# A change to a kernel

A Trainium2 kernel in raw Bass. Each change is traced through the code before it is run; then its result is given, and at the end why.

## The inputs

From the reference program:

~~~python
kernel_name = 'mk_flamingo_gated_d1_seqx_r4_ec1fc5'
~~~

The reference program's inputs, by name, type and shape:

~~~text
x: float32 [32, 256, 256]
ctx_1024: float32 [32, 77, 256]
g_xattn: float32 [1]
g_ffn: float32 [1]
L0_xattn_ln_g: float32 [256]
L0_xattn_ln_b: float32 [256]
L0_xattn_w_in: float32 [1024, 256]
L0_xattn_wp_w1: float32 [128, 256]
L0_xattn_wp_b1: float32 [128]
L0_xattn_wp_ln_g: float32 [128]
L0_xattn_wp_ln_b: float32 [128]
L0_xattn_wp_w2: float32 [3, 128]
L0_xattn_wp_b2: float32 [3]
L0_xattn_w_out: float32 [256, 1024]
L0_xattn_b_out: float32 [256]
L0_ffn_Wq: float32 [256, 256]
L0_ffn_Wk: float32 [256, 256]
L0_ffn_Wv: float32 [256, 256]
L0_ffn_Wo: float32 [256, 256]
L0_ffn_Wff: float32 [256, 256]
~~~

## The kernel

This version passes the check below. Parts that the changes do not touch are left out, as marked.

~~~python
import concourse.bass as bass
from concourse import mybir
from contextlib import ExitStack
F32 = mybir.dt.float32
F16 = mybir.dt.float16
ALU = mybir.AluOpType
ACT = mybir.ActivationFunctionType
AX = mybir.AxisListType
P = 128
NB, NQ, DIM = 32, 256, 256
MK = 77
H, DH = 8, 128
FH, FD = 16, 16
KT = DIM // P
HD = H * DH
ROWS = NB * NQ
NT = ROWS // P
NPAIR = NB // 2
PR = 2 * NQ
PT = PR // P
PM = 2 * MK
HM = H * MK
HT = -(-HM // P)
CROWS = NB * MK
XT, NG = 8, 4
CSTEP = CROWS // NG
CG = -(-CSTEP // P)
START = 2
EPS = 1e-5
# ... lines 30 to 32 left out
ALL = slice(None)
WS, FV, MS, VS = 64.0, 8.0, 64.0, 16.0
HEAD_PARTS = [(0, 3), (3, 6), (6, 8)]
HM_TILES = [(0, 1), (2, 3), (4,)]
HM_ROWS = [min(P, HM - P * t) for t in range(HT)]
# ... lines 38 to 44 left out
def build(nc, x, ctx_in, g_x, g_f, ln_g, ln_b, w_in, w_inT, w1T, b1, wln_g, wln_b, w2T, b2, w_outT, b_out,
# ... lines 46 to 54 left out
    with ExitStack() as keep:
        def sb(name, shape, dt=F32):
            return keep.enter_context(nc.sbuf_tensor(name, shape, dt))
        def pair(name, shape):
            return {half: sb(name + half, shape, F16) for half in "hl"}
        w = {
            "wT": pair("wT", [P, KT, HD]), "wN": pair("wN", [P, H, DIM]), "woutT": pair("woutT", [P, H, DIM]),
            "wq": pair("wq", [P, KT, DIM]), "wk": pair("wk", [P, KT, DIM]), "wv": pair("wv", [P, KT, DIM]),
            "wof": pair("wof", [P, KT, 2 * DIM]), "ident": sb("ident", [P, P]),
            "gcol": sb("gcol", [P, KT]), "bcol": sb("bcol", [P, KT]),
            "tg": sb("tg", [P, 2]), "cvec": sb("cvec", [P, H]), "wwv": sb("wwv", [P, H]),
            "stats": sb("stats", [P, NT, 2]), "zcT": pair("zcT", [P, KT, CROWS]),
            "mhalf": sb("mhalf", [P, PT * H]), "phalf": sb("phalf", [P, H]), "xin": sb("xin", [P, PT, DIM]),
            "x_ready": keep.enter_context(nc.semaphore("x_ready")), "kr": pair("kr", [P, 2 * DIM]),
            "kr_stored": keep.enter_context(nc.semaphore("kr_stored")),
# ... lines 70 to 74 left out
def setup_phase(nc, ctx, w, a):
    x_rows, c_rows = a["x_rows"], a["c_rows"]
    rk_rows, kr_rows, fixed_rows = a["rk_rows"], a["kr_rows"], a["fixed_rows"]
    def sb(name, shape, dt=F32):
        return ctx.enter_context(nc.sbuf_tensor(name, shape, dt))
    def ps(name, shape):
        return ctx.enter_context(nc.psum_tensor(name, shape, F32))
    def sem(name):
        return ctx.enter_context(nc.semaphore(name))
    full = {
        "wT": sb("s_wT", [P, KT, HD]), "wN": sb("s_wN", [P, H, DIM]), "woutT": sb("s_woutT", [P, H, DIM]),
        "wq": sb("s_wq", [P, KT, DIM]), "wk": sb("s_wk", [P, KT, DIM]), "wv": sb("s_wv", [P, KT, DIM]),
        "wo": sb("s_wo", [P, KT, DIM]),
    }
# ... lines 89 to 103 left out
    ones = sb("s_ones", [P, P])
# ... lines 105 to 107 left out
    w1T_sb, w2T_sb = sb("s_w1T", [P, 2, DH]), sb("s_w2T", [DH, 3])
    rows8 = sb("s_rows8", [H, 3, DH])
    b2row = sb("s_b2", [H, 3])
    gram = sb("s_gram", [P, KT, DIM])
    zs, zg = sb("s_zs", [P, KT]), sb("s_zg", [P, KT])
    sums = sb("s_sums", [P, KT, 2])
    spread = sb("s_spread", [P, KT, P])
    bu = sb("s_bu", [P, KT, DIM])
    wmean = sb("s_wmean", [P, KT * H])
    wcT = sb("s_wcT", [P, KT, HD])
    fcs = sb("s_fcs", [P, H])
    dec = sb("s_dec", [P, H])
    fe = sb("s_fe", [P, 2, H])
    h1, h1s, h1v = sb("s_h1", [H, DH]), sb("s_h1s", [H, 6]), sb("s_h1v", [H, 4])
    h1T = sb("s_h1T", [DH, H])
    lg = sb("s_lg", [H, 8])
    dgw = sb("s_dgw", [H, 3, H])
    mix = sb("s_mix", [P, 3, H])
# ... lines 126 to 128 left out
    with ExitStack() as looped:
        def in_loop(name, shape):
            return looped.enter_context(nc.sbuf_tensor(name, shape, F32))
        xin, xa = in_loop("s_xin", [P, 2, XT, DIM]), in_loop("s_xa", [P, 2, XT, DIM + 4])
        cin, cTf = in_loop("s_cin", [P, CG, DIM]), in_loop("s_cTf", [P, 2, KT, P])
    hm = sb("s_hm", [P, KT, HD])
    kz, krs = sb("s_kz", [P, 2, DIM]), sb("s_krs", [P, 2, DIM + 1])
# ... lines 136 to 141 stand in the diff
    early, loaded = sem("s_early"), sem("s_loaded")
    x_loaded, c_loaded = [sem("s_xl0"), sem("s_xl1")], sem("s_cl")
    xvar_ready, xr_ready, xnm_ready = sem("s_xvr"), sem("s_xrr"), sem("s_xnr")
    z_ready, grammed, hm_ready = sem("s_zr"), sem("s_grammed"), sem("s_hmr")
    c_var, c_rstd, cnm_ready, cz_ready = sem("s_cvr"), sem("s_crr"), sem("s_cnr"), sem("s_czr")
    ct_turned, ct_full, ct_ready, zc_kept = sem("s_ctt"), sem("s_ctf"), sem("s_ctr"), sem("s_zck")
    f_ready, f_used, ksq_ready, rk_ready = sem("s_fr"), sem("s_fu"), sem("s_ksq"), sem("s_rk")
    kst_ready, kT_ready, kT_stored = sem("s_kstr"), sem("s_kTr"), sem("s_kTs")
    consts, step, turns = sem("s_consts"), sem("s_step"), sem("s_turns")
    pe_step, act_step, pool_step = sem("s_pe"), sem("s_act"), sem("s_pool")
# ... lines 152 to 163 stand in the diff
            def sp_wait(ready, value):
                sp.wait_ge(ready, value)
                sp.sem_inc(turns, 1)
# ... lines 167 to 175 left out
            def keep_c(i):
                sp_wait(ct_ready, i * CG + CG + START)
# ... lines 178 to 286 left out
        def _(dve):
            done = [0]
            def link(ins):
                done[0] += 1
                ins.then_inc(step, 1)
                dve.wait_ge(step, done[0])
            def tail_link(name, ins):
                link(ins)
                assert done[0] == DVE_TAIL[name]
# ... lines 296 to 316 left out
                nc.vector.tensor_copy(w["stats"][:, bass.ds((i * 2 + half) * XT, XT), 0], xmv[:, half, :, 0])
# ... lines 318 to 321 left out
                nc.vector.tensor_copy(w["stats"][:, bass.ds((i * 2 + half) * XT, XT), 1], xrs[:, half, :])
# ... lines 323 to 371 left out
            link(nc.vector.tensor_reduce(wmean[:], full["wT"][:].rearrange("p k (h d) -> p (k h) d", d=DH), AX.X, ALU.add))
            nc.vector.tensor_scalar(wmean[:], wmean[:], -1.0 / DH, None, ALU.mult).then_inc(wmean_ready, 1)
            dve.wait_ge(wT_half, 1)
            nc.vector.scalar_tensor_tensor(w["wT"]["l"][:], full["wT"][:], WS, w["wT"]["h"][:],
                                           ALU.mult, ALU.subtract).then_inc(wT_split, 1)
# ... lines 377 to 390 left out
            dve.wait_ge(kst_ready, NG)
# ... lines 392 to 396 left out
            dve.wait_ge(ct_full, NG * CG + START)
            nc.vector.tensor_reduce(sums[:, :, 1], csums[:].rearrange("p n k -> p k n"), AX.X, ALU.add)
            def split_rest(n):
                name = LATER[n]
# ... lines 401 to 406 stand in the diff
            link(nc.vector.tensor_tensor(zg[:], zs[:], w["gcol"][:], ALU.mult))
            link(nc.vector.scalar_tensor_tensor(sums[:, :, 0], w["bcol"][:], float(ROWS), zg[:], ALU.mult, ALU.add))
# ... lines 409 to 412 left out
            for k, cols in enumerate(upper):
                last = nc.vector.tensor_tensor(gram[:, k, cols], gram_ps[k][:, cols], g_bc[:, cols], ALU.mult)
            tail_link("gramg", last)
            for k, cols in enumerate(upper):
# ... lines 417 to 422 stand in the diff
            link(last)
            for k, cols in enumerate(upper):
# ... lines 425 to 462 stand in the diff
                last = nc.vector.scalar_tensor_tensor(kz[:, n, :], b_bc[:], krs[:, n, DIM:DIM + 1], kz[:, n, :],
                                                      ALU.mult, ALU.add)
# ... lines 465 to 478 stand in the diff
            for j in range(3):
# ... lines 480 to 507 stand in the diff
                act.wait_ge(cnm_ready, i + 1)
                for t in range(CG):
                    last = nc.scalar.activation(cz[:, bass.ds(i * CG + t, 1), 0:DIM], cin[:, t:t + 1, :], ACT.Identity,
                                                scale=crs[:, t:t + 1], bias=cnm[:, t:t + 1])
                last.then_inc(cz_ready, 1)
            def tiles(i):
                def turned(t):
                    at, seen = CPOS[t]
                    act.wait_ge(ct_turned, i * CG + t + 1 + START)
                    if t == 0:
                        act.wait_ge(zc_kept, i * 32 + START)
# ... lines 519 to 546 left out
            for k in range(KT):
                for h in range(H):
                    heads = slice(h * DH, (h + 1) * DH)
                    last = nc.scalar.activation(wcT[:, k, heads], full["wT"][:, k, heads], ACT.Identity,
                                                bias=wmean[:, k * H + h:k * H + h + 1])
            last.then_inc(wc_ready, 1)
            act.wait_ge(loaded, 16 * N_LOADS)
            nc.scalar.activation(w["tg"][:], gates[:], ACT.Tanh).then_inc(act_step, 1)
            act.wait_ge(act_step, 1)
            nc.scalar.activation(tgw[:], w["tg"][:, 0:1], ACT.Copy, scale=WS).then_inc(act_step, 1)
            for name in LATER:
                if name == "woutT":
                    act.wait_ge(act_step, 2)
# ... lines 560 to 571 stand in the diff
                nc.scalar.activation(hm[:, k, :].rearrange("p (c n) -> p c n", n=512), f_ps[:, 2 * k:2 * k + 2, :],
                                     ACT.Copy).then_inc(hm_ready, 1)
            keep_keys(1)
            rows = kstT[:].rearrange("h (i n) -> h i n", n=CSTEP)
            for n in range(NG // 2):
                act.wait_ge(pe_step, PE_TAIL[f"turned{n}"])
                steps = slice(2 * n, 2 * n + 2)
                nc.scalar.activation(rows[:, steps, 0:512], f_ps[0:2 * H, steps, :], ACT.Copy).then_inc(kT_ready, 1)
            act.wait_ge(step, DVE_TAIL["lmax"])
            nc.scalar.activation(lg[:, 5:8], lg[:, 0:3], ACT.Exp, bias=lg[:, 3:4],
                                 accum_out=lg[:, 4:5]).then_inc(act_step, 1)
            act.wait_ge(pe_step, PE_TAIL["kzT"])
            nc.scalar.activation(kzT["h"][:].rearrange("p k n -> p (k n)"), f_ps[:, 0, :], ACT.Copy).then_inc(kr_act, 1)
            act.wait_ge(kr_pe, 1)
            nc.scalar.activation(ku["h"][:].rearrange("p h b -> p (h b)"), f_ps[:, 1, 0:NB * H], ACT.Copy,
                                 scale=1.0 / WS).then_inc(kr_act, 1)
# ... lines 588 to 598 left out
        def _(pe):
# ... lines 600 to 641 left out
            def reached(name, last):
                passed[0] += 1
                assert passed[0] == PE_TAIL[name]
                last.then_inc(pe_step, 1)
# ... lines 646 to 653 stand in the diff
                                            wff_sb[:, k, :], start=(k == 0), stop=(k == KT - 1))
            reached("wof", last)
            pe.wait_ge(step, DVE_TAIL["spread"])
# ... lines 657 to 671 stand in the diff
                reached(f"keys{n}", last)
# ... lines 673 to 684 stand in the diff
                for k in range(KT):
                    if m == 0 and k == 1:
                        pe.wait_ge(step, DVE_TAIL["lower"])
                    for c in range(2):
# ... lines 689 to 695 stand in the diff
                pe.wait_ge(hm_ready, n + 1)
                for i in (2 * n, 2 * n + 1):
                    for t in range(CG - 1):
                        last = turn_stats(f_ps[0:2 * H, i, t * P:(t + 1) * P], i, t)
                reached(f"turned{n}", last)
            def correlate(a):
                for h in range(4 * a, 4 * a + 4):
                    for k in range(KT):
                        last = nc.tensor.matmul(gram_ps[a][:, (h % 4) * DH:(h % 4 + 1) * DH],
                                                wcT[:, k, h * DH:(h + 1) * DH], hm[:, k, h * DH:(h + 1) * DH],
                                                start=(k == 0), stop=(k == KT - 1))
# ... lines 707 to 723 stand in the diff
                for n in range(2):
# ... lines 725 to 735 stand in the diff
                    rows = {half: kzT[half][:, k, :].rearrange("p (b h) -> p b h", h=H) for half in "hl"}
# ... lines 737 to 746 stand in the diff
            for n, (x, y) in enumerate(("hh", "hl", "lh")):
                if n == 1:
                    pe.wait_ge(kr_dve, 4)
                for c in range(2):
                    for j in range(4):
# ... lines 752 to 765 stand in the diff
    nc.tensor.matmul(out, a["h"][at], b["l"][bt], start=False, stop=False)
    return nc.tensor.matmul(out, a["l"][at], b["h"][bt], start=False, stop=last)
def moments(nc, link, k0, st, ft, scale=1.0):
    half = DH // 2
# ... lines 770 to 792 left out
WORK = 3
# ... lines 794 to 796 left out
SCORES = 4 * GROUPS
# ... lines 798 to 809 left out
q1.o E2 X27 q2.o q3 zz0 zz0.h q3.o S14 S15 zz1 q4 zz1.h M28 X28 zz0.l M29 zz1.l M30 X29 q4.o X30 q5 M31 pq0 pq0.h q6
q5.o X31 L2 pk0 pq0.l R6 pk0.h R7 pq1 P6 P7 q6.o E3 q7 pk0.l pq1.h L3 O2 pq1.l O2. O3 q7.o pk1 parts0 back0 qs1 V0 O3.
G4 pk1.h F1 pk1.l V3 F2 V0.h parts1 V0.l S0 G4.h F3 M0 qpow M1 G0 V3.h G4.l X0 V3.l S1 back2 F4 G3 qs2 back1 G0.h G3.h
# ... lines 813 to 828 stand in the diff
pv1.v V2.h M7 V5 R0 M8 X6 V5.h P0 G2.l M9 V5.l sqe1 X7 V4 V2.l S5 rk X8 R1 X9 d0 M10 V4.h S6 X10 M11 d0.o X11 m0.h M12
P1 X12 V4.l S7 d1 M13 R2 d2 E0 M14 L0 X13 X14 M15 S8 d1.o X15 m1.h wq m0.l M16 m1.l d2.o P2 M17 d3 S9 R3 X16 X17 d3.o
d4 vt0 M18 P3 M19 m2.h vt1 m3.h m2.l d5 d4.o X18 X19 S10 S11 m3.l E1 m4.h d5.o M20 M21 M22 X20 m4.l ldy M23 m5.h m5.l
# ... lines 832 to 836 left out
+X16 +X17 +M18 +P3 +M19 +S10 +M20 +X18 +X19 +M21 +S11 +R4 +X20 +E1 +M22 +L1 +X21 +S12 +M23 +P4 +X22 +X23 +M24 +S13
+X24 +M25 +R5 +X25 +M26 +P5 +X26 +M27 +X27 +S14 +M28 +S15 +X28 +E2 +M29 +O0 +X29 +M30 +X30 +M31 +X31 +L2 +O1 +res +R6
# ... lines 839 to 844 stand in the diff
def late(step):
    return step[0] in "SMXRPELOF" or step == "out"
def lead(step):
    if step in MOVED:
        return MOVED[step]
    if late(step):
        return 2
    return 0 if step.split(".")[0].rstrip("0123456789") in ("z", "zT", "fk", "q", "ldx") else 1
def plain(token):
    return token.lstrip("+")
# ... lines 855 to 866 left out
def main_phase(nc, ctx, w, x_rows, out_rows, rk_rows, kr_rows, sq_rows, fixed_rows, parts):
    def sb(name, shape, dt=F32):
        return ctx.enter_context(nc.sbuf_tensor(name, shape, dt))
    def ps(name, shape):
        return ctx.enter_context(nc.psum_tensor(name, shape, F32))
    def sem(name):
# ... lines 873 to 887 stand in the diff
    l2v, l2r = sb("l2v", [P, PT]), sb("l2r", [P, PT])
    qk = {a: pair(a, [P, 2, PR]) for a in "qk"}
# ... lines 890 to 893 left out
    nm, sums = sb("nm", [P, 2 * SCORES]), sb("sums", [P, 2 * SCORES])
# ... lines 895 to 899 left out
    filled, drained = [sem(f"filled{s}") for s in range(WORK)], [sem(f"drained{s}") for s in range(WORK)]
    init, rk_in, kr_in, x_ready = sem("init"), sem("rk_in"), sem("kr_in"), w["x_ready"]
    vt_in, krc_ready = [sem("vt_first"), sem("vt_second")], sem("krc_ready")
    rk_turned, rk_kept, rkc_ready, const_in = sem("rk_turned"), sem("rk_kept"), sem("rkc_ready"), sem("const_in")
    sq_stored, sq_in, wq_in, m_ready = sem("sq_stored"), [sem("sq_first"), sem("sq_rest")], sem("wq_in"), sem("m_ready")
    z_ready = sem("z_ready")
    qsq_ready, rq_ready, wqr_ready, sq_ready = sem("qsq"), sem("rq_ready"), sem("wqr_ready"), sem("sq_ready")
    v2_ready, r2_ready, zz_ready = sem("v2_ready"), sem("r2_ready"), sem("zz_ready")
    hi_ready = [sem("hi_first"), sem("hi_second"), sem("hi_third")]
# ... lines 909 to 915 left out
    xT_ready, ot_half, st_ready = sem("xT_ready"), sem("ot_half"), sem("st_ready")
# ... lines 917 to 925 left out
        last = {}
# ... lines 927 to 976 left out
    def run(eng, a_part, b_part, passed=None):
        def part_of(s, pair):
            (b_part if late(s) else a_part)(s, pair)
        def short_turns(first, order):
            waiting = [[(first + n, s) for n in range(2) for s in CHUNKS[slot::WORK]] for slot in range(WORK)]
            def pass_over(slot, upto=None):
# ... lines 983 to 992 stand in the diff
                    slot = A_INDEX[s] % WORK
                    pass_over(slot, (t, s))
                    waiting[slot].pop(0)
# ... lines 996 to 1003 left out
    with nc.Block() as block:
        @block.sync
# ... lines 1006 to 1011 stand in the diff
            sp.sem_inc(ot_done, OT_CREDIT)
            def sp_wait(ready, value):
                sp.wait_ge(ready, value)
                sp.sem_inc(turns, 1)
            def sp_wait_drained(pair, *names):
                if none_before(pair):
                    return
                for s, name in latest(names):
                    sp_wait(drained[s], uses(name, pair) + 1)
            def sp_wait_filled(pair, *names):
                if none_before(pair):
                    return
                for s, name in latest(names):
                    sp_wait(filled[s], uses(name, pair) + 1)
# ... lines 1026 to 1106 left out
        def _(pe):
            ident = w["ident"]
            def a_part(e, a):
# ... lines 1110 to 1174 left out
                elif kind in ("pq", "pk"):
                    wait_drained(pe, a, "zz0", "zz1")
# ... lines 1177 to 1179 left out
                elif kind == "pv":
                    wait_drained(pe, a, "zz0", "zz1")
                    for r in range(2):
                        for k in range(KT):
                            last = products(nc, bk[:, r * DIM:(r + 1) * DIM],
# ... lines 1185 to 1191 stand in the diff
            def b_part(step, b):
                if step == "out":
                    return
# ... lines 1195 to 1197 left out
                if kind == "S":
                    (b2, t, k), i = unit(n // 2), n % 2
                    if n % 4 == 0:
                        pe.wait_ge(stack_in[n // 4], b * 32 + 32 + START)
# ... lines 1202 to 1237 left out
        def _(act):
            def a_part(e, a):
# ... lines 1240 to 1250 left out
                elif e == "a0" and part == "v":
                    wait_filled(act, a, e)
                    act.wait_ge(sq_stored, a * 16)
                    nc.scalar.activation(sqT[:], bank(e)[0:H, :], ACT.Copy, scale=MS).then_inc(sqT_ready, 1)
                elif e == "a0" and part == "h":
                    wait_filled(act, a, e)
                    act.wait_ge(wq_in, a * 32)
                    nc.scalar.activation(wqT["h"][AUX:AUX + H, :], bank(e)[AUX:AUX + H, :], ACT.Copy,
                                         scale=MS).then_inc(hi_ready[lead("a0.h")], 1)
                elif part == "h":
# ... lines 1261 to 1266 left out
                        act.wait_ge(parts_stored[int(e[-1])], a * 64)
                    if e[0] == "V":
# ... lines 1269 to 1275 stand in the diff
                        nc.scalar.activation(rk_all[0:KR_ROW, HT - 1, :], pvb[0:KR_ROW, 0, P:P + NB], ACT.Copy,
                                             scale=WS * WS / FV).then_inc(rk_kept, 1)
                elif e[:-1] == "pv" and part == "v":
                    c = int(e[-1])
                    wait_filled(act, a, e)
                    act.wait_ge(vs_ready, a * GROUPS + START)
                    drain(nc.scalar.activation(v[:, 2 * c:2 * c + 2, :], bank(e)[:, :].rearrange("p (t o) -> p t o", o=DIM),
                                               ACT.Copy, scale=VS / WS), e)
            def b_part(step, b):
# ... lines 1285 to 1287 left out
                if kind == "X":
# ... lines 1289 to 1292 left out
                    for jj in range(2):
                        nc.scalar.activation(prob[:, g % PG, e, j + jj, :], sc[n % SC][:, jj * NQ:(jj + 1) * NQ], ACT.Exp,
                                             bias=nm[:, u + jj:u + jj + 1],
# ... lines 1296 to 1360 left out
                def link(k, ins):
                    ins.then_inc(a_step, 1)
                    dve.wait_ge(a_step, a * A_STEPS + k)
# ... lines 1364 to 1370 left out
                    nc.vector.tensor_copy(st4[:], w["stats"][:, bass.ds(a * PT, PT), :]).then_inc(st_ready, 1)
# ... lines 1372 to 1458 left out
                def link(k, ins):
                    ins.then_inc(b_step, 1)
                    dve.wait_ge(b_step, b * B_STEPS + k)
# ... lines 1462 to 1532 left out
~~~

## The check

Each version is built for the chip and then run in the instruction-level simulator with its race detector on. The run must end, and the outputs must be finite and agree with the reference within bounds. A version can fail by a data race, a semaphore race, a deadlock, NaN or inf, wrong values, a read of memory that it has not written, or a refusal by the build. The simulator fills memory that was never written with NaN and refuses most reads of bytes that still belong to an earlier tile.

## Change 1, to the kernel above

~~~diff
--- before.py
+++ after.py
@@ -136,6 +136,11 @@
     kzT = {half: sb("s_kzT" + half, [P, KT, NB * H], F16) for half in "hl"}
     ku = {half: sb("s_ku" + half, [DH, H, NB], F16) for half in "hl"}
     fc = sb("s_fc", [P, H, DH])
+    def kept(name, shape, dt=F32):
+        return a["keep"].enter_context(nc.sbuf_tensor(name, shape, dt, side="right"))
+    w["norm"], w["xTf"], w["qst"] = kept("norm", [P, PT, DIM]), kept("xTf", [P, PR]), kept("qst", [P, PT, H, 6])
+    w["fk"] = {half: kept("fk" + half, [P, 2 * HM], F16) for half in "hl"}
+    w["xT"] = {half: kept("xT" + half, [P, KT, PR], F16) for half in "hl"}
     gram_ps = [ps(f"s_gram{k}", [P, 512]) for k in range(KT)]
     t_ps = [ps(f"s_tps{k}", [P, 512]) for k in range(2)]
     f_ps = ps("s_fps", [P, 4, 512])
@@ -152,12 +157,17 @@
     kr_pe, kr_act, kr_dve, member_ready, fixed_stored, fixed_ready = sem("s_krp"), sem("s_kra"), sem("s_krd"), sem("s_mem"), sem("s_fxs"), sem("s_fx")
     wT_half, wT_split, w_half, wof_half = sem("s_wTh"), sem("s_wTs"), sem("s_wh"), sem("s_wofh")
     wmean_ready, wc_ready = sem("s_wm"), sem("s_wc")
+    rows_ready, first_filled, first_high, first_low = sem("s_rows"), sem("s_ff"), sem("s_fh"), sem("s_fl")
     LATER = ("wN", "wq", "wk", "wv", "woutT")
     N_EARLY, N_LOADS = 5, 17
     CPOS = [(P * t, 0) for t in range(CG - 1)] + [(CSTEP - P, CG * P - CSTEP)]
     def wait_slot(eng, ready, i, t):
         if t != 1:
             eng.wait_ge(ready, i * CG + max(t - 1, 0) + START)
+    FIRST_BANKS = {"zT0": t_ps[1][:, :], "zT1": f_ps[:, 0, :], "fk0": t_ps[1][:, :], "fk1": f_ps[:, 1, :],
+                   "fk2": f_ps[:, 2, :], **{f"q{c}": (t_ps[1], gram_ps[0])[c % 2][:, :] for c in range(2 * PT)}}
+    def first_bank(name):
+        return FIRST_BANKS[name]
     with nc.Block() as block:
         @block.sync
         def _(sp):
@@ -401,6 +411,26 @@
                 dve.wait_ge(w_half, n + 1)
                 nc.vector.scalar_tensor_tensor(w[name]["l"][:], full[name][:], tgw[:, 0:1] if name == "woutT" else WS,
                                                w[name]["h"][:], ALU.mult, ALU.subtract)
+            def first_xT(c):
+                dve.wait_ge(first_high, 2 * c + 2)
+                nc.vector.tensor_tensor(w["xT"]["l"][:, c, :], w["xTf"][:], w["xT"]["h"][:, c, :],
+                                        ALU.subtract).then_inc(first_low, 1)
+            def first_fk(c):
+                lo, hi = (x * 2 * MK for x in HEAD_PARTS[c])
+                dve.wait_ge(first_high, 5 + c)
+                nc.vector.scalar_tensor_tensor(w["fk"]["l"][:, lo:hi], first_bank(f"fk{c}")[:, 0:hi - lo], FV / WS,
+                                               w["fk"]["h"][:, lo:hi], ALU.mult, ALU.subtract).then_inc(first_low, 1)
+            def first_q(c):
+                dve.wait_ge(first_filled, 6 + c)
+                for h in range(4):
+                    last = nc.vector.bn_stats(w["qst"][:, c // 2, 4 * (c % 2) + h, :],
+                                              first_bank(f"q{c}")[:, h * DH:(h + 1) * DH])
+                last.then_inc(first_low, 1)
+            dve.wait_ge(w["x_ready"], 16)
+            for t in range(PT):
+                last = nc.vector.tensor_scalar(w["norm"][:, t, :], w["xin"][:, t, :], w["stats"][:, t, 0:1],
+                                               w["stats"][:, t, 1:2], ALU.subtract, ALU.mult)
+            last.then_inc(rows_ready, 1)
             dve.wait_ge(pe_step, PE_TAIL["gram"])
             nc.vector.tensor_copy(zs[:, 0:1], gram_ps[0][:, DIM:DIM + 1])
             link(nc.vector.tensor_copy(zs[:, 1:2], gram_ps[1][:, DIM:DIM + 1]))
@@ -417,6 +447,7 @@
                 last = nc.vector.scalar_tensor_tensor(gram[:, k, cols], b_bc[:, cols], zs[:, k:k + 1], gram[:, k, cols],
                                                       ALU.mult, ALU.add)
             link(last)
+            first_xT(0)
             dve.wait_ge(pe_step, PE_TAIL["spread"])
             for k, cols in enumerate(upper):
                 last = nc.vector.tensor_scalar(bu[:, k, cols], t_ps[0][:, cols], w["bcol"][:, k:k + 1], None, ALU.mult)
@@ -425,38 +456,33 @@
                 last = nc.vector.scalar_tensor_tensor(gram[:, k, cols], gram[:, k, cols], w["gcol"][:, k:k + 1],
                                                       bu[:, k, cols], ALU.mult, ALU.add)
             tail_link("gram", last)
-            dve.wait_ge(pe_step, PE_TAIL["fe"])
-            means = t_ps[1][:, DIM:DIM + 2 * H].rearrange("p (h j) -> p j h", j=2)
-            nc.vector.tensor_scalar(fe[:, 0, :], means[:, 0], 1.0 / ROWS, None, ALU.mult)
-            tail_link("fe", nc.vector.tensor_scalar(fe[:, 1, :], means[:, 1], 1.0 / CROWS, None, ALU.mult))
-            dve.wait_ge(pe_step, PE_TAIL["lower"])
-            tail_link("lower", nc.vector.tensor_copy(gram[:, 1, 0:P], t_ps[1][:, 0:P]))
-            dve.wait_ge(wof_half, 2)
-            tail_link("wof", nc.vector.scalar_tensor_tensor(
-                w["wof"]["l"][:, :, DIM:2 * DIM], f_ps[:, 3, :].rearrange("p (k c) -> p k c", c=DIM), WS,
-                w["wof"]["h"][:, :, DIM:2 * DIM], ALU.mult, ALU.subtract))
-            dve.wait_ge(loaded, 16 * N_LOADS)
-            dve.wait_ge(pe_step, PE_TAIL["h1"])
-            link(nc.vector.tensor_tensor(h1[:], t_ps[0][0:H, DIM:DIM + DH], rows8[:, 0, :], ALU.add))
-            link(nc.vector.bn_stats(h1s[:], h1[:]))
-            link(nc.vector.bn_aggr(h1v[:, 0:2], h1s[:]))
-            tail_link("h1var", nc.vector.tensor_scalar(h1v[:, 1:2], h1v[:, 1:2], EPS, None, ALU.add))
-            split_rest(0)
-            dve.wait_ge(pool_step, 3)
-            link(nc.vector.tensor_scalar(h1[:], h1[:], h1v[:, 0:1], h1v[:, 2:3], ALU.subtract, ALU.mult))
-            link(nc.vector.tensor_tensor(h1[:], h1[:], rows8[:, 1, :], ALU.mult))
-            link(nc.vector.tensor_tensor(h1[:], h1[:], rows8[:, 2, :], ALU.add))
-            tail_link("h1", nc.vector.tensor_scalar(h1[:], h1[:], 0.0, None, ALU.max))
-            split_rest(1)
-            split_rest(2)
             def correlation(a):
                 heads = slice(a * 4, a * 4 + 4)
                 link(nc.vector.tensor_tensor(fc[:, heads, :], gram_ps[a][:, :].rearrange("p (h d) -> p h d", d=DH),
                                              bc(offdiag[:].unsqueeze(1), [P, 4, DH]), ALU.mult))
                 link(nc.vector.tensor_tensor(fc[:, heads, :], fc[:, heads, :], fc[:, heads, :], ALU.mult))
                 tail_link(f"fcsum{a}", nc.vector.tensor_reduce(fcs[:, heads], fc[:, heads, :], AX.X, ALU.add))
-            dve.wait_ge(pe_step, PE_TAIL["h1T"])
-            tail_link("h1T", nc.vector.tensor_copy(h1T[:], t_ps[0][:, 0:H]))
+            first_xT(1)
+            for c in range(3):
+                first_fk(c)
+            dve.wait_ge(pe_step, PE_TAIL["lower"])
+            tail_link("lower", nc.vector.tensor_copy(gram[:, 1, 0:P], t_ps[0][:, DIM:DIM + P]))
+            dve.wait_ge(wof_half, 2)
+            tail_link("wof", nc.vector.scalar_tensor_tensor(
+                w["wof"]["l"][:, :, DIM:2 * DIM], f_ps[:, 3, :].rearrange("p (k c) -> p k c", c=DIM), WS,
+                w["wof"]["h"][:, :, DIM:2 * DIM], ALU.mult, ALU.subtract))
+            for n in range(len(LATER)):
+                split_rest(n)
+            dve.wait_ge(pe_step, PE_TAIL["fe"])
+            means = t_ps[0][:, DIM + P:DIM + P + 2 * H].rearrange("p (h j) -> p j h", j=2)
+            nc.vector.tensor_scalar(fe[:, 0, :], means[:, 0], 1.0 / ROWS, None, ALU.mult)
+            tail_link("fe", nc.vector.tensor_scalar(fe[:, 1, :], means[:, 1], 1.0 / CROWS, None, ALU.mult))
+            dve.wait_ge(loaded, 16 * N_LOADS)
+            dve.wait_ge(pe_step, PE_TAIL["h1"])
+            link(nc.vector.tensor_tensor(h1[:], t_ps[0][0:H, 0:DH], rows8[:, 0, :], ALU.add))
+            link(nc.vector.bn_stats(h1s[:], h1[:]))
+            link(nc.vector.bn_aggr(h1v[:, 0:2], h1s[:]))
+            tail_link("h1var", nc.vector.tensor_scalar(h1v[:, 1:2], h1v[:, 1:2], EPS, None, ALU.add))
             dve.wait_ge(kr_act, 2)
             link(nc.vector.tensor_tensor(kz[:], krs[:, :, 0:DIM], bc(g_bc[:].unsqueeze(1), [P, 2, DIM]), ALU.mult))
             for n in range(2):
@@ -465,14 +491,24 @@
             last.then_inc(kr_dve, 1)
             dve.wait_ge(pe_step, PE_TAIL["corr0"])
             correlation(0)
-            dve.wait_ge(pe_step, PE_TAIL["logits"])
-            link(nc.vector.tensor_tensor(lg[:, 0:3], t_ps[1][0:H, 0:3], b2row[:], ALU.add))
-            tail_link("lmax", nc.vector.tensor_reduce(lg[:, 3:4], lg[:, 0:3], AX.X, ALU.max, negate=True))
+            dve.wait_ge(pool_step, 3)
+            link(nc.vector.tensor_scalar(h1[:], h1[:], h1v[:, 0:1], h1v[:, 2:3], ALU.subtract, ALU.mult))
+            link(nc.vector.tensor_tensor(h1[:], h1[:], rows8[:, 1, :], ALU.mult))
+            link(nc.vector.tensor_tensor(h1[:], h1[:], rows8[:, 2, :], ALU.add))
+            tail_link("h1", nc.vector.tensor_scalar(h1[:], h1[:], 0.0, None, ALU.max))
+            first_q(0)
             dve.wait_ge(pe_step, PE_TAIL["corr1"])
             correlation(1)
+            dve.wait_ge(pe_step, PE_TAIL["h1T"])
+            tail_link("h1T", nc.vector.tensor_copy(h1T[:], t_ps[0][:, DH:DH + H]))
+            first_q(1)
+            dve.wait_ge(pe_step, PE_TAIL["logits"])
+            link(nc.vector.tensor_tensor(lg[:, 0:3], t_ps[0][0:H, DH + H:DH + H + 3], b2row[:], ALU.add))
+            tail_link("lmax", nc.vector.tensor_reduce(lg[:, 3:4], lg[:, 0:3], AX.X, ALU.max, negate=True))
             dve.wait_ge(kr_act, 3)
             nc.vector.scalar_tensor_tensor(kzT["l"][:].rearrange("p k n -> p (k n)"), f_ps[:, 0, :], 1.0,
                                            kzT["h"][:].rearrange("p k n -> p (k n)"), ALU.mult, ALU.subtract).then_inc(kr_dve, 1)
+            first_q(2)
             dve.wait_ge(act_step, 3)
             link(nc.vector.reciprocal(lg[:, 4:5], lg[:, 4:5]))
             link(nc.vector.tensor_scalar(lg[:, 5:8], lg[:, 5:8], lg[:, 4:5], None, ALU.mult))
@@ -480,28 +516,31 @@
                 last = nc.vector.tensor_scalar(dgw[:, j, :], w["ident"][0:H, 0:H], lg[:, 5 + j:6 + j], None, ALU.mult)
             tail_link("dgw", last)
             dve.wait_ge(pe_step, PE_TAIL["norms"])
-            tail_link("dec", nc.vector.tensor_copy(dec[:], t_ps[0][:, DIM:DIM + H]))
+            tail_link("dec", nc.vector.tensor_copy(dec[:], t_ps[0][:, DH + 2 * H:DH + 3 * H]))
+            first_q(3)
             link(nc.vector.tensor_scalar(tb[:], tb[:], w["tg"][0:1, 0:1], FV, ALU.mult, ALU.mult))
             link(nc.vector.tensor_copy(fixed[:, 0, 0, :], tb[:]))
             nc.vector.tensor_tensor(fixed[:, 0, 1, :], tb[:], fixed[:, 0, 0, :], ALU.subtract).then_inc(fixed_ready, 1)
-            split_rest(3)
-            split_rest(4)
             dve.wait_ge(kr_act, 4)
             nc.vector.scalar_tensor_tensor(ku["l"][:].rearrange("p h b -> p (h b)"), f_ps[:, 1, 0:NB * H], 1.0 / WS,
                                            ku["h"][:].rearrange("p h b -> p (h b)"), ALU.mult, ALU.subtract).then_inc(kr_dve, 1)
+            first_q(4)
+            first_q(5)
             dve.wait_ge(wof_half, 1)
             nc.vector.scalar_tensor_tensor(w["wof"]["l"][:, :, 0:DIM], full["wo"][:], WS, w["wof"]["h"][:, :, 0:DIM],
                                            ALU.mult, ALU.subtract)
             dve.wait_ge(pe_step, PE_TAIL["mix"])
-            link(nc.vector.tensor_copy(mix[:].rearrange("p a h -> p (a h)"), t_ps[0][:, 0:3 * H]))
+            link(nc.vector.tensor_copy(mix[:].rearrange("p a h -> p (a h)"), t_ps[0][:, 2 * DH - 3 * H:2 * DH]))
             dve.wait_ge(act_step, 4)
             link(nc.vector.tensor_tensor(dec[:], dec[:], mix[:, 1, :], ALU.mult))
             nc.vector.tensor_tensor(w["cvec"][:], dec[:], mix[:, 0, :], ALU.add)
             link(nc.vector.tensor_copy(w["wwv"][:], mix[:, 2, :]))
+            first_q(6)
             dve.wait_ge(kr_act, 5)
             nc.vector.scalar_tensor_tensor(w["kr"]["l"][:].rearrange("p (c o) -> p c o", c=2), f_ps[:, 2:4, 0:DIM], FV / WS,
                                            w["kr"]["h"][:].rearrange("p (c o) -> p c o", c=2),
                                            ALU.mult, ALU.subtract).then_inc(kr_dve, 1)
+            first_q(7)
         @block.scalar
         def _(act):
             def c_norm(i):
@@ -560,12 +599,26 @@
                 nc.scalar.activation(w[name]["h"][:], full[name][:], ACT.Copy,
                                      scale=tgw[:, 0:1] if name == "woutT" else WS).then_inc(w_half, 1)
             nc.scalar.activation(w["wof"]["h"][:, :, 0:DIM], full["wo"][:], ACT.Copy, scale=WS).then_inc(wof_half, 1)
+            def first_xT(c, part):
+                act.wait_ge(first_filled, c + 1)
+                if part == "f":
+                    act.wait_ge(first_low, c)
+                nc.scalar.activation(w["xT"]["h"][:, c, :] if part == "h" else w["xTf"][:], first_bank(f"zT{c}"), ACT.Identity,
+                                     scale=w["gcol"][:, c:c + 1], bias=w["bcol"][:, c:c + 1]).then_inc(first_high, 1)
+            for part in "hf":
+                first_xT(0, part)
+            first_xT(1, "h")
             act.wait_ge(pe_step, PE_TAIL["wof"])
             nc.scalar.activation(w["wof"]["h"][:, :, DIM:2 * DIM], f_ps[:, 3, :].rearrange("p (k c) -> p k c", c=DIM),
                                  ACT.Copy, scale=WS).then_inc(wof_half, 1)
             def keep_keys(n):
                 act.wait_ge(pe_step, PE_TAIL[f"keys{n}"])
                 nc.scalar.activation(krs[:, n, :], gram_ps[n][:, 0:DIM + 1], ACT.Copy).then_inc(kr_act, 1)
+            first_xT(1, "f")
+            for c, (lo, hi) in enumerate(HEAD_PARTS):
+                act.wait_ge(first_filled, 3 + c)
+                nc.scalar.activation(w["fk"]["h"][:, lo * PM:hi * PM], first_bank(f"fk{c}")[:, 0:(hi - lo) * PM], ACT.Copy,
+                                     scale=FV / WS).then_inc(first_high, 1)
             keep_keys(0)
             for k in range(KT):
                 act.wait_ge(pe_step, PE_TAIL[f"hm{k}"])
@@ -646,8 +699,31 @@
             for k, (cols, n) in enumerate(GRAM):
                 last = nc.tensor.matmul(gram_ps[k][:, cols], zeros[:, 0:P], zeros[:, 0:n], start=False, stop=True)
             reached("gram", last)
+            def first_zT(c):
+                for t in range(PT):
+                    last = nc.tensor.transpose(first_bank(f"zT{c}")[:, t * P:(t + 1) * P], w["norm"][:, t, c * P:(c + 1) * P],
+                                               w["ident"][:])
+                last.then_inc(first_filled, 1)
+            def first_fk(c):
+                lo, hi = HEAD_PARTS[c]
+                for h in range(lo, hi):
+                    for k in range(KT):
+                        last = products(nc, first_bank(f"fk{c}")[:, (h - lo) * PM:(h - lo + 1) * PM],
+                                        w["wT"], (ALL, k, slice(h * DH, (h + 1) * DH)),
+                                        w["zcT"], (ALL, k, slice(0, PM)), k == 0, k == KT - 1)
+                last.then_inc(first_filled, 1)
+            def first_q(c):
+                t, half = c // 2, c % 2
+                pe.wait_ge(first_low, 3 if c == 0 else 4 + c)
+                for k in range(KT):
+                    last = products(nc, first_bank(f"q{c}"), w["xT"], (ALL, k, slice(t * P, (t + 1) * P)),
+                                    w["wT"], (ALL, k, slice(half * 512, (half + 1) * 512)), k == 0, k == KT - 1)
+                last.then_inc(first_filled, 1)
+            pe.wait_ge(rows_ready, 1)
+            first_zT(0)
+            pe.wait_ge(f_used, NG * CG + START)
+            first_zT(1)
             pe.wait_ge(loaded, 16 * N_LOADS)
-            pe.wait_ge(f_used, NG * CG + START)
             for m in range(KT):
                 for k in range(KT):
                     last = nc.tensor.matmul(f_ps[:, 3, m * DIM:(m + 1) * DIM], woT_sb[:, k, m * P:(m + 1) * P],
@@ -657,15 +733,14 @@
             for k in range(KT):
                 last = nc.tensor.matmul(t_ps[0][:, k * P:(k + 1) * P], spread[:, k, :], w["ident"][:], start=True, stop=True)
             reached("spread", last)
-            for h in range(H):
-                for k in range(KT):
-                    last = nc.tensor.matmul(t_ps[1][:, DIM + 2 * h:DIM + 2 * h + 2], full["wT"][:, k, h * DH:(h + 1) * DH],
-                                            sums[:, k, :], start=(k == 0), stop=(k == KT - 1))
-            reached("fe", last)
+            pe.wait_ge(first_high, 2)
+            first_fk(0)
+            first_fk(1)
+            first_fk(2)
             def key_sums(n):
-                for half in range(2):
-                    i = 2 * n + half
-                    for t in range(CG):
+                for t in range(CG):
+                    for half in range(2):
+                        i = 2 * n + half
                         last = nc.tensor.matmul(gram_ps[n][half * SB * H:(half + 1) * SB * H, 0:DIM + 1],
                                                 krm[:, i * CG + t, :, :].rearrange("p b h -> p (b h)"),
                                                 cz[:, i * CG + t, :], start=(t == 0), stop=(t == CG - 1))
@@ -673,12 +748,10 @@
             pe.wait_ge(kr_dve, 1)
             pe.wait_ge(step, DVE_TAIL["gramg"])
             key_sums(0)
-            pe.wait_ge(step, DVE_TAIL["fe"])
-            reached("lower", nc.tensor.transpose(t_ps[1][:, 0:P], gram[:, 0, P:DIM], w["ident"][:]))
-            for k in range(2):
-                last = nc.tensor.matmul(t_ps[0][0:H, DIM:DIM + DH], fe[:, k, :], w1T_sb[:, k, :], start=(k == 0), stop=(k == 1))
-            reached("h1", last)
+            pe.wait_ge(step, DVE_TAIL["gram"])
+            reached("lower", nc.tensor.transpose(t_ps[0][:, DIM:DIM + P], gram[:, 0, P:DIM], w["ident"][:]))
             pe.wait_ge(wc_ready, 1)
+            pe.wait_ge(first_low, 5)
             for m in range(KT):
                 if m == 1:
                     pe.wait_ge(step, DVE_TAIL["wof"])
@@ -689,7 +762,16 @@
                         last = nc.tensor.matmul(f_ps[:, 2 * m + c, :], gram[:, k, m * P:(m + 1) * P],
                                                 wcT[:, k, c * 512:(c + 1) * 512], start=(k == 0), stop=(k == KT - 1))
                 reached(f"hm{m}", last)
+            for h in range(H):
+                for k in range(KT):
+                    last = nc.tensor.matmul(t_ps[0][:, DIM + P + 2 * h:DIM + P + 2 * h + 2], full["wT"][:, k, h * DH:(h + 1) * DH],
+                                            sums[:, k, :], start=(k == 0), stop=(k == KT - 1))
+            reached("fe", last)
             key_sums(1)
+            pe.wait_ge(step, DVE_TAIL["fe"])
+            for k in range(2):
+                last = nc.tensor.matmul(t_ps[0][0:H, 0:DH], fe[:, k, :], w1T_sb[:, k, :], start=(k == 0), stop=(k == 1))
+            reached("h1", last)
             def turn_stats(dst, i, t):
                 return nc.tensor.transpose(dst, kst[:, i * CG + t, :, :].rearrange("p a h -> p (a h)"), w["ident"][:])
             def turn_keys(n):
@@ -707,17 +789,20 @@
                 reached(f"corr{a}", last)
             pe.wait_ge(kst_ready, NG)
             pe.wait_ge(rk_ready, 2 * NG + START)
-            turn_keys(0)
-            pe.wait_ge(step, DVE_TAIL["h1"])
-            reached("h1T", nc.tensor.transpose(t_ps[0][:, 0:H], h1[:], w["ident"][0:H, 0:H]))
             pe.wait_ge(hm_ready, KT)
             pe.wait_ge(kr_act, 1)
             correlate(0)
-            pe.wait_ge(step, DVE_TAIL["h1T"])
-            reached("logits", nc.tensor.matmul(t_ps[1][0:H, 0:3], h1T[:], w2T_sb[:], start=True, stop=True))
+            turn_keys(0)
+            first_q(0)
             pe.wait_ge(kr_act, 2)
             correlate(1)
             turn_keys(1)
+            pe.wait_ge(step, DVE_TAIL["h1"])
+            reached("h1T", nc.tensor.transpose(t_ps[0][:, DH:DH + H], h1[:], w["ident"][0:H, 0:H]))
+            pe.wait_ge(step, DVE_TAIL["fcsum0"])
+            first_q(1)
+            pe.wait_ge(step, DVE_TAIL["h1T"])
+            reached("logits", nc.tensor.matmul(t_ps[0][0:H, DH + H:DH + H + 3], h1T[:], w2T_sb[:], start=True, stop=True))
             pe.wait_ge(kr_dve, 2)
             pe.wait_ge(kT_ready, 1)
             for k in range(KT):
@@ -725,11 +810,13 @@
                     last = nc.tensor.transpose(f_ps[:, 0, k * NB * H + n * P:k * NB * H + (n + 1) * P],
                                                kz[:, n, k * P:(k + 1) * P], w["ident"][:])
             reached("kzT", last)
-            pe.wait_ge(step, DVE_TAIL["fcsum1"])
-            reached("norms", nc.tensor.matmul(t_ps[0][:, DIM:DIM + H], ones[:], fcs[:], start=True, stop=True))
+            first_q(2)
+            pe.wait_ge(step, DVE_TAIL["ladd"])
+            reached("norms", nc.tensor.matmul(t_ps[0][:, DH + 2 * H:DH + 3 * H], ones[:], fcs[:], start=True, stop=True))
             for i in range(NG):
                 last = turn_stats(gram_ps[1][0:2 * H, i * P:(i + 1) * P], i, CG - 1)
             reached("last", last)
+            first_q(3)
             pe.wait_ge(kr_dve, 3)
             for h in range(H):
                 for k in range(KT):
@@ -737,10 +824,12 @@
                     last = products(nc, f_ps[:, 1, h * NB:(h + 1) * NB], w["wT"], (ALL, k, slice(h * DH, (h + 1) * DH)),
                                     rows, (ALL, ALL, h), k == 0, k == KT - 1)
             last.then_inc(kr_pe, 1)
+            first_q(4)
             pe.wait_ge(step, DVE_TAIL["dgw"])
             pe.wait_ge(step, DVE_TAIL["dec"])
-            reached("mix", nc.tensor.matmul(t_ps[0][:, 0:3 * H], ones[0:H, :], dgw[:].rearrange("p a h -> p (a h)"),
+            reached("mix", nc.tensor.matmul(t_ps[0][:, 2 * DH - 3 * H:2 * DH], ones[0:H, :], dgw[:].rearrange("p a h -> p (a h)"),
                                             start=True, stop=True))
+            first_q(5)
             pe.wait_ge(kT_ready, 2)
             pe.wait_ge(w_half, len(LATER))
             pe.wait_ge(kr_act, 4)
@@ -752,14 +841,16 @@
                         last = nc.tensor.matmul(f_ps[32 * j:32 * j + NB, 2 + c, 0:DIM], ku[x][:, 2 * j + c, :],
                                                 w["woutT"][y][:, 2 * j + c, :], start=(n == 0), stop=(n == 2))
             last.then_inc(kr_pe, 1)
+            first_q(6)
+            first_q(7)
 STEP_LINKS = 4 + 8 + 7
 DVE_LOOPS = 4 + 1 + 4 + NG * STEP_LINKS - 8
-_TAIL = ["zs", "zg", "sums", "spread", "gramg", "gramb", "bu", "gram", "fe", "lower", "wof",
-         "h1add", "h1bn", "h1aggr", "h1var", "h1norm", "h1g", "h1b", "h1", "h1T", "kzg", "fcmask0", "fcsq0", "fcsum0",
-         "ladd", "lmax", "fcmask1", "fcsq1", "fcsum1", "lrec", "lscale", "dgw", "dec"]
+_TAIL = ["zs", "zg", "sums", "spread", "gramg", "gramb", "bu", "gram", "lower", "wof", "fe",
+         "h1add", "h1bn", "h1aggr", "h1var", "kzg", "fcmask0", "fcsq0", "fcsum0", "h1norm", "h1g", "h1b", "h1",
+         "fcmask1", "fcsq1", "fcsum1", "h1T", "ladd", "lmax", "lrec", "lscale", "dgw", "dec"]
 DVE_TAIL = {name: DVE_LOOPS + 1 + n for n, name in enumerate(_TAIL)}
-_TURNS = ["gram", "wof", "spread", "fe", "keys0", "lower", "h1", "hm0", "hm1", "keys1", "turned0", "h1T", "corr0", "logits",
-          "corr1", "turned1", "kzT", "norms", "last", "mix"]
+_TURNS = ["gram", "wof", "spread", "keys0", "lower", "hm0", "hm1", "fe", "keys1", "h1", "corr0", "turned0", "corr1",
+          "turned1", "h1T", "logits", "kzT", "norms", "last", "mix"]
 PE_TAIL = {name: 1 + n for n, name in enumerate(_TURNS)}
 def products(nc, out, a, at, b, bt, first=True, last=True):
     nc.tensor.matmul(out, a["h"][at], b["h"][bt], start=first, stop=False)
@@ -813,16 +904,14 @@
 G0.l G3.l pv0 out M2
 """.split()
 HEAD = """
-fk0 fk1 fk0.h fk1.h fk0.l fk1.l fk2 V1 ldx fk2.h z fk2.l V1.h V1.l zT0 zT0.h zT0.f zT0.l zT1 zT1.h zT1.f zT1.l q0 q0.o
-q1 q2 q1.o q2.o q3 q3.o q4 q4.o q5 q6 +ldx q5.o V0 q6.o q7 q7.o V0.h V3 qs1 G4 V0.l G4.h G0 G4.l G3 V3.h V3.l qpow
-G0.h G3.h G0.l G3.l +G1 qs2 +a0 +G5 +rk +a0.v +z +a0.h +G5.h +a0.l +G5.l +aux +V5 +G1.h +G2 +wq +G2.h +G2.l +G1.l +V2
-+V2.h +sqe0 +sqe1 +fk0 +V2.l +d0 +fk0.h +fk0.l +V5.h +V4 +d0.o +V5.l +V4.h +fk1 +fk1.h +m0.h +V4.l +fk1.l +d1 +fk2
-+d1.o +m1.h +d2 +m0.l +vt0 +d3 +vt1 +d2.o +m2.h +m1.l +m2.l +fk2.h +V1 +fk2.l +d3.o +d4 +ldy +V1.h +d5 +V1.l +d4.o
-+m3.h +m4.h +zT0 +zT0.h +m3.l +m4.l +zT1 +zT0.f +zT1.h +d5.o +zT0.l +y0 +m5.h +m5.l +zT1.f +zT1.l +y0.o +y1 +q0 +q1
-+y1.o +ln1 +lpow +q0.o +q1.o +q2 +ln2 +q3 +q2.o +q3.o +zz0 +zz0.h +zz1 +zz0.l +zz1.h +q4 +zz1.l +q5 +q4.o +q5.o +pq0
-+q6 +pq0.h +pk0 +pk0.h +pq0.l +pq1 +pq1.h +q6.o +pk0.l +q7 +pq1.l +q7.o +parts0 +G4 +pk1 +pk1.h +qs1 +V0 +V0.h +G4.h
-+V0.l +pk1.l +G0 +V3 +V3.h +qpow +G4.l +V3.l +G3 +G0.h +G3.h +back0 +S0 +G0.l +parts1 +M0 +back2 +G3.l +qs2 +M1 +pv0
-+back1 +S1 +M2 +X0
+V1 ldx V1.h V1.l +ldx V0 V0.h V3 qs1 G4 V0.l G4.h G0 G4.l G3 V3.h V3.l qpow G0.h G3.h G0.l G3.l +G1 qs2 +a0 +G5 +rk
++a0.v +z +a0.h +G5.h +a0.l +G5.l +aux +V5 +G1.h +G2 +wq +G2.h +G2.l +G1.l +V2 +V2.h +sqe0 +sqe1 +fk0 +V2.l +d0 +fk0.h
++fk0.l +V5.h +V4 +d0.o +V5.l +V4.h +fk1 +fk1.h +m0.h +V4.l +fk1.l +d1 +fk2 +d1.o +m1.h +d2 +m0.l +vt0 +d3 +vt1 +d2.o
++m2.h +m1.l +m2.l +fk2.h +V1 +fk2.l +d3.o +d4 +ldy +V1.h +d5 +V1.l +d4.o +m3.h +m4.h +zT0 +zT0.h +m3.l +m4.l +zT1
++zT0.f +zT1.h +d5.o +zT0.l +y0 +m5.h +m5.l +zT1.f +zT1.l +y0.o +y1 +q0 +q1 +y1.o +ln1 +lpow +q0.o +q1.o +q2 +ln2 +q3
++q2.o +q3.o +zz0 +zz0.h +zz1 +zz0.l +zz1.h +q4 +zz1.l +q5 +q4.o +q5.o +pq0 +q6 +pq0.h +pk0 +pk0.h +pq0.l +pq1 +pq1.h
++q6.o +pk0.l +q7 +pq1.l +q7.o +parts0 +G4 +pk1 +pk1.h +qs1 +V0 +V0.h +G4.h +V0.l +pk1.l +G0 +V3 +V3.h +qpow +G4.l
++V3.l +G3 +G0.h +G3.h +back0 +S0 +G0.l +parts1 +M0 +back2 +G3.l +qs2 +M1 +pv0 +back1 +S1 +M2 +X0
 """.split()
 TAIL = """
 pv0.v a0 X1 G1 G5 a0.v S2 a0.h M3 a0.l X2 G5.h aux G5.l res X3 M4 G1.h X4 M5 G2 G1.l pv1 S3 sqe0 X5 V2 M6 S4 G2.h
@@ -839,6 +928,7 @@
 +O0. +R7 +P6 +P7 +E3 +O1. +L3 +O2 +O2. +O3 +O3. +F1 +F2 +F3 +F4 +out
 """.split()
 MOVED = {step: n for n, steps in {0: "G0 G0.h G0.l G3 G3.h G3.l G4 G4.h G4.l V0 V0.h V0.l V1 V1.h V1.l V3 V3.h V3.l qpow qs1 qs2", 1: "M0 M1 M2 S0 S1 X0", 2: "back3 pv0.v pv1 pv1.v res"}.items() for step in steps.split()}
+FIRST = {"fk0", "fk1", "fk2", "q0", "q1", "q2", "q3", "q4", "q5", "q6", "q7", "z", "zT0", "zT1"}
 CHUNKS = [s for s in ORDER if any(t.startswith(s + ".") for t in ORDER)]
 A_INDEX = {name: k for k, name in enumerate(CHUNKS)}
 WORK_USES = [len(range(s, len(CHUNKS), WORK)) for s in range(WORK)]
@@ -873,15 +963,14 @@
         return ctx.enter_context(nc.semaphore(name))
     def pair(name, shape):
         return {half: sb(name + half, shape, F16) for half in "hl"}
-    xin, xTf = w["xin"], sb("xTf", [P, PR])
-    norm = sb("norm", [P, PT, DIM])
-    fk, G, Vp = pair("fk", [P, 2 * HM]), pair("G", [P, KT, 2 * HM]), pair("Vp", [P, 2, HT, DIM])
+    xin, xTf, norm, fk, xT, qst = (w[name] for name in ("xin", "xTf", "norm", "fk", "xT", "qst"))
+    G, Vp = pair("G", [P, KT, 2 * HM]), pair("Vp", [P, 2, HT, DIM])
     VT, krT = pair("VT", [P, KT, 2, VTC]), pair("krT", [P, KT, NB * KRH])
-    xT, mT, zzT, oT = pair("xT", [P, KT, PR]), pair("mT", [P, 2, HT, 2 * P]), pair("zzT", [P, KT, PR]), pair("oT", [P, 2, PR])
+    mT, zzT, oT = pair("mT", [P, 2, HT, 2 * P]), pair("zzT", [P, KT, PR]), pair("oT", [P, 2, PR])
     sqE, md = sb("sqE", [P, HT, PR]), sb("md", [P, 2, PR])
     rk_all, rkc = sb("rk_all", [P, HT, NB]), sb("rkc", [P, HT, 2])
     aux, sqT, wqT = sb("aux", [P, PT, P]), sb("sqT", [H, PR]), pair("wqT", [AUX + H, PR])
-    st4, qst, qft = sb("st4", [P, PT, 2]), sb("qst", [P, PT, H, 6]), sb("qft", [P, 5, PT, H])
+    st4, qft = sb("st4", [P, PT, 2]), sb("qft", [P, 5, PT, H])
     rq = sb("rq", [P, PT, H])
     x2S, l2s, l2m = sb("x2S", [P, PT, DIM]), sb("l2s", [P, PT, 6]), sb("l2m", [P, PT, 2])
     l2t = sb("l2t", [P, PT, 2])
@@ -983,10 +1072,13 @@
                 left_out = []
                 while waiting[slot] and waiting[slot][0] != upto:
                     t, s = waiting[slot].pop(0)
-                    assert not 0 <= t - lead(s) < NPAIR
+                    assert not 0 <= t - lead(s) < NPAIR or (t == lead(s) and s in FIRST)
                     left_out.append((t, s))
                 if passed and left_out:
                     passed(left_out)
+            present = {(first + (token[0] == "+"), plain(token)) for token in order}
+            for slot in range(WORK):
+                pass_over(slot, next(use for use in waiting[slot] if use in present))
             for token in order:
                 s, t = plain(token), first + (token[0] == "+")
                 if s in A_INDEX:
@@ -1006,6 +1098,10 @@
         def _(sp):
             for waited in (*stack_in, ob_ready, vs_ready, stored):
                 sp.sem_inc(waited, START)
+            sp.sem_inc(z_ready, 1)
+            sp.sem_inc(st_ready, 1)
+            sp.sem_inc(xT_ready, KT)
+            sp.sem_inc(hi_ready[lead("fk0.h")], 3)
             sp.sem_inc(sc_ready, SC_CREDIT)
             sp.sem_inc(exp_done, EXP_CREDIT)
             sp.sem_inc(pv_done, PV_CREDIT)
@@ -1185,7 +1281,7 @@
                                             zzT, (ALL, k, slice((2 * c + r) * P, (2 * c + r + 1) * P)),
                                             w["wv"], (ALL, k), k == 0, k == KT - 1)
                 fill(last, e)
-                if e == "fk2" and isinstance(a, int) and a == 0:
+                if e == "V3" and isinstance(a, int) and a == 0:
                     pe.wait_ge(rk_in, 32)
                     nc.tensor.transpose(pvb[:, 0, 0:P], md[:, 0, 0:P], ident[:])
                     nc.tensor.transpose(pvb[0:KR_ROW, 0, P:P + NB], md[0:NB, 1, 0:KR_ROW], ident[0:NB, 0:NB]).then_inc(rk_turned, 1)
@@ -1269,7 +1365,7 @@
                         act.wait_ge(vt_in[int(e[-1]) // 3], a * 32)
                     dst, src, scale = emptied(e, "h")
                     nc.scalar.activation(dst, src, ACT.Copy, scale=scale).then_inc(hi_ready[lead(e + ".h")], 1)
-                    if e == "fk2" and isinstance(a, int) and a == 0:
+                    if e == "V3" and isinstance(a, int) and a == 0:
                         act.wait_ge(rk_turned, 1)
                         nc.scalar.activation(rk_all[:, 0:HT - 1, :].rearrange("p t b -> p (t b)"), pvb[:, 0, 0:P], ACT.Copy,
                                              scale=WS * WS / FV).then_inc(rk_kept, 1)
~~~

### Trace

1. Hunks in order.
 - Setup allocations: `norm`, `xTf`, `qst`, `fk`, `xT` through `a["keep"]`, `side="right"`.
 - Semaphores `rows_ready`, `first_filled`, `first_high`, `first_low`; `FIRST_BANKS` over `t_ps[1]`, `f_ps` 0 to 2, `gram_ps[0]`.
 - DVE: norm rows, `first_xT`, `first_fk`, `first_q`; tail reordered; small results moved to columns of `t_ps[0]`.
 - ACT: `first_xT`, fk highs.
 - PE: zT, fk, q for pair 0; `key_sums` loop swap; reordered turns; `_TAIL`, `_TURNS`.
 - Main: `HEAD` without pair 0's fk, z, zT, q; `FIRST`, a relaxed assert, early `pass_over`; the buffers taken from `w`; SP credits; the `fk2` hook moved to `V3`.

2. Space. The kept bytes are norm 4096, xTf 2048, qst 768, fk 2·1232·2 = 4928 and xT 2·2·512·2 = 4096, 15936 together. Main drops the same names, so its sum is unchanged. Setup's total cannot be formed from the printed lines. The dict `a` is built in left-out lines, so `a["keep"]` is not visible.

3. First writes of the new buffers. `norm` reads `xin` after `dve.wait_ge(w["x_ready"], 16)` and `stats` tiles 0 to 3, which this engine had filled by the end of its first loop trip. The DMA that raises `x_ready` is left out. `rows_ready` follows `dve.wait_ge(ct_full, NG * CG + START)`, so PE's `first_zT(0)` writes `t_ps[1]` after the context turns were emptied. `first_zT(1)` takes `f_ps` bank 0 after `f_used`.

4. Count `first_high` and `first_low`. ACT: xT0 h, f give 1, 2; xT1 h gives 3; xT1 f waits `first_low` 1 and gives 4; fk gives 5, 6, 7. DVE: xT0 waits 2, xT1 waits 2·1+2 = 4, fk waits 5 + c. `first_low` becomes 1, 2, then 3, 4, 5. Is `xTf` overwritten while DVE reads it? No: `act.wait_ge(first_low, c)` with c = 1. ACT's `first_xT(1, "f")` and DVE's `first_xT(0)` form no cycle, since the latter needs only 2.

5. fk banks. fk0 waits `first_high` 2, when both ACT reads of `t_ps[1]` are done. Part 0 spans 3·154 = 462 columns and part 2 308, within 512. DVE reads a bank only after ACT's increment for that part, while ACT moves to another bank. `zcT` columns 0 to 153 were made in the loop. Each head's group closes before the next `start`, so cleared bits hurt nothing.

6. `key_sums` now alternates halves within one bank. Does the second `start` clear the first's bits? Only if they share a quadrant. The Trainium skill's PSUM page clears the bank over the written 32-partition quadrants, and groups in other quadrants stay independent. `SB` is left out; with NB/NG = 8 batches a step, SB·H = 64, so the halves are 0-63 and 64-127. Harmless on that reading.

7. hm. `pe.wait_ge(first_low, 5)` means DVE has finished fk2, hence ACT has passed all of its reads, so `f_ps` 0 to 2 are free; bank 3 waits for `DVE_TAIL["wof"]`. `lower` waits for `DVE_TAIL["gram"]`, later than the spread reads of `t_ps[0]`.

8. `t_ps[0]` columns: lower 256-383, fe 384-399, h1 0-127, h1T 128-135, logits 136-138, norms 144-151, mix 232-255. Sharing a bank demands order, not just disjoint columns. fe follows the wait on `lower` in hm0; h1 waits for `fe`; h1T waits for `h1`; logits waits for `h1T`; norms waits for `ladd`; mix waits for `dec`. Every PE write is after the last DVE read, and a new `start` cannot spoil a closed result.

9. `gram_ps`. `correlate(0)` waits `kr_act` 1 (keys0 copied), `correlate(1)` waits 2. q1 into `gram_ps[0]` waits `fcsum0`. The `last` turns into `gram_ps[1]` used to stand behind `fcsum1`; now `ladd` stands there, which comes after `fcsum1` in `_TAIL`, so that guard still holds.

10. q. `first_q(0)` on PE waits `first_low` 3, fk0 off `t_ps[1]`, both xT lows included. For c ≥ 1 the wait is 4 + c: q1 at 5, q2 at 6 (q0 read), q3 at 7 (q1 read), q7 at 11 (q5 read). DVE waits `first_filled` 6 + c; PE's count is zT 2, fk 5, q0 6, q7 13. All agree.

11. Is there a cycle? PE tail: corr0, turned0, q0, corr1, turned1, h1T, q1, logits, kzT, q2, norms, last, q3, ku, q4, mix, q5, kr products, q6, q7. DVE: corr0, h1, q0, corr1, h1T, q1, logits, kzT.l, q2, dgw, dec, q3, ku.l, q4, q5, mix, q6, kr.l, q7. PE's q4 needs `first_low` 8, DVE's q2, which precedes dgw. mix needs `dec`, before DVE's q3. q5 needs DVE's q3, right after dec. The `kr_dve` 4 wait needs ku.l, before DVE's q4. q6 needs q4, which DVE reaches without mix. ACT reads turned0, turned1, then lmax, then kzT, in that order. Nothing circles.

12. Step numbers. `_TURNS` matches the `reached` calls: lower 5, hm1 7, fe 8, keys1 9, h1 10, corr0 11, mix 20. `_TAIL` from `fe` on: four h1 links, kzg, three fc0, four h1, three fc1, h1T, ladd, lmax, lrec, lscale, dgw, dec. The DVE links appear in exactly that order; the added instructions use `then_inc` on other semaphores and do not shift `done`.

13. Moved splits. All five `split_rest` now precede fe; `woutT` needs `w_half` 5, which ACT reaches after `act_step` 2, and nothing there depends on DVE's later work. The low half is still ahead of `kr_dve` 4.

14. Main. Skipped uses have t = 0 and `lead` 0 and lie in `FIRST`, so the assert passes. lead-0 `.h` steps missing for pair 0 are fk0 to fk2, matched by `sem_inc(hi_ready[lead("fk0.h")], 3)`; `V1.h` then reaches 4 only with both increments. `z_ready` and `st_ready` get 1, `xT_ready` gets KT. `+ldx` may overwrite `xin` once its setup reader has finished. Whether a skipped step also fed `a_step` is in left-out lines.

15. Early `pass_over` also runs for `TAIL`. Its callback `passed` is left out. In `HEAD` every count starts at zero, so passing three slots at once needs no wait on an earlier drain; for `TAIL` the effect cannot be settled from print.

16. `V3` hook. PE writes `pvb` after `rk_in` 32 and ACT copies after `rk_turned`; both moved to the same step, and V3 sits before `+rk` and before any pv work. `HEAD` puts PE's V3 before ACT's V3.h.

17. Weighing. No printed line yields a fault. Remaining doubts are unseen: the position of the `xin` load, `passed`, and setup space. The riskiest new access is q1 into `gram_ps[0]`, closed by `pe.wait_ge(step, DVE_TAIL["fcsum0"])`. The forecast is a pass.

Verdict before the run: it passes the check (chance of passing: 77 in 100).

### Result

The version passed the check. It also gave the right result on a Trainium2 chip.

## Why change 1 passed

A near version failed with a data race:

~~~text
PsumBankConflict: PSUM bank conflict (core 0): DVE READ(s_tps0) and the earlier PE WRITE(s_tps0) both use PSUM bank 2, partitions 0-31, and nothing orders them: the earlier instruction is PE instruction #578 and engine DVE is only synchronized with PE instructions through #567.
Prior Instruction I-1887 :  PE Matmult wait:S[s_step]>=103 out=[dt.float32@s_tps0_set+144:[[512, 128], [1, 8]]] in=[dt.float32@s_fcs_set:[[8, 128], [1, 8]], dt.float32@s_ones_set:[[128, 128], [1, 128]]] start_tensor_calc=True stop_tensor_calc=True tile_size=(128, 128) tile_position=(0, 0)  update:S[s_pe]++1
[cut]
~~~

From that version to this one:

~~~diff
--- before.py
+++ after.py
@@ -472,5 +472,5 @@
                 w["wof"]["l"][:, :, DIM:2 * DIM], f_ps[:, 3, :].rearrange("p (k c) -> p k c", c=DIM), WS,
                 w["wof"]["h"][:, :, DIM:2 * DIM], ALU.mult, ALU.subtract))
-            for n in range(3):
+            for n in range(len(LATER)):
                 split_rest(n)
             dve.wait_ge(pe_step, PE_TAIL["fe"])
@@ -522,10 +522,8 @@
             link(nc.vector.tensor_copy(fixed[:, 0, 0, :], tb[:]))
             nc.vector.tensor_tensor(fixed[:, 0, 1, :], tb[:], fixed[:, 0, 0, :], ALU.subtract).then_inc(fixed_ready, 1)
-            split_rest(3)
             dve.wait_ge(kr_act, 4)
             nc.vector.scalar_tensor_tensor(ku["l"][:].rearrange("p h b -> p (h b)"), f_ps[:, 1, 0:NB * H], 1.0 / WS,
                                            ku["h"][:].rearrange("p h b -> p (h b)"), ALU.mult, ALU.subtract).then_inc(kr_dve, 1)
             first_q(4)
-            split_rest(4)
             first_q(5)
             dve.wait_ge(wof_half, 1)
@@ -814,5 +812,5 @@
             reached("kzT", last)
             first_q(2)
-            pe.wait_ge(step, DVE_TAIL["fcsum1"])
+            pe.wait_ge(step, DVE_TAIL["ladd"])
             reached("norms", nc.tensor.matmul(t_ps[0][:, DH + 2 * H:DH + 3 * H], ones[:], fcs[:], start=True, stop=True))
             for i in range(NG):
@@ -1079,4 +1077,7 @@
                 if passed and left_out:
                     passed(left_out)
+            present = {(first + (token[0] == "+"), plain(token)) for token in order}
+            for slot in range(WORK):
+                pass_over(slot, next(use for use in waiting[slot] if use in present))
             for token in order:
                 s, t = plain(token), first + (token[0] == "+")
~~~

The easiest place to break was the norms matmul. This change puts the logits in `t_ps[0]`, where the norms also go, and moves DVE's `correlation(1)` ahead of the logits add. In the earlier kernel `_TAIL` had `ladd` before `fcsum1` and the logits in `t_ps[1]`, so waiting for `fcsum1` was enough.

The line that keeps it right is `pe.wait_ge(step, DVE_TAIL["ladd"])`. The near version waited for `fcsum1` there. DVE_LOOPS is 77, so `fcsum1` is 103, the message's `S[s_step]>=103`, while `ladd` is 105.

The named write, at column 144 = DH + 2 * H, is norms. PE #567 to #578 spans four kzT transposes, six q2 matmuls and norms, so #567 is the logits matmul. The DVE read is therefore very likely the logits add, `t_ps[0][0:H, DH + H:DH + H + 3]`. Disjoint columns do not help: the message objects to the shared bank and partitions 0-31, and the Trainium skill's PSUM page states the same bank-and-quadrant rule. That page also says such a collision raises an error on the chip; no chip run of the near version is shown.

The trace in hindsight. The forecast was right. Step 8 decided it: "Sharing a bank demands order, not just disjoint columns" and "norms waits for `ladd`". Step 9 also checked that `ladd` still covers `fcsum1`. Step 17 ranked q1 into `gram_ps[0]` riskiest; the near run shows norms was the tight place.

One step is false. Step 14: "lead-0 `.h` steps missing for pair 0 are fk0 to fk2". `zT0.h` and `zT1.h` have left HEAD too, also at lead 0, five in all; the credit to `xT_ready` of KT stands for `zT0.l` and `zT1.l`.

The other counts hold on recount. Steps 3, 6, 14 and 15 leaned on left-out lines (`ct_full`, `SB`, `a_step`, `passed`). The pass settles the doubts over space, the `xin` load and `passed` for these inputs.

To carry over. When small results are gathered into one PSUM bank and another engine's steps are reordered, recheck that each matmul into the bank waits for the last read of that bank by that engine in its new order, not for its own operand alone.
